# A change to a kernel

A Trainium2 kernel in Tile. Each change is traced through the code before it is run; then its result is given, and at the end why.

## The inputs

The reference program's inputs, by name, type and shape:

~~~text
L0_attn_hidden_states: float32 [32, 256, 128]
L0_attn_rel_pos: float32 [1]
L0_attn_Wq: float32 [128, 128]
L0_attn_Wk: float32 [128, 128]
L0_attn_Wv: float32 [128, 128]
L0_attn_Wo: float32 [128, 128]
L0_ffn_w_router: float32 [16, 128]
L0_ffn_gate_up_proj: float32 [16, 128, 512]
L0_ffn_down_proj: float32 [16, 256, 128]
L0_ffn_w_gate: float32 [256, 128]
L0_ffn_w_up: float32 [256, 128]
L0_ffn_w_down: float32 [128, 256]
L1_attn_Wq: float32 [128, 128]
L1_attn_bq: float32 [128]
L1_attn_Wk: float32 [128, 128]
L1_attn_bk: float32 [128]
L1_attn_Wv: float32 [128, 128]
L1_attn_bv: float32 [128]
L1_attn_Wo: float32 [128, 128]
L1_attn_bo: float32 [128]
L1_ffn_attention_mask: float32 [4, 1, 512, 512]
L1_ffn_position_ids: int32 [4, 512]
L1_ffn_router_w: float32 [128, 1]
L1_ffn_router_b: float32 [1]
L1_ffn_wq: float32 [128, 128]
L1_ffn_wk: float32 [128, 128]
L1_ffn_wv: float32 [128, 128]
L1_ffn_wo: float32 [128, 128]
L1_ffn_w1: float32 [128, 512]
L1_ffn_w2: float32 [512, 128]
L1_ffn_ln1: float32 [128]
L1_ffn_ln2: float32 [128]
~~~

## The kernel

This version passes the check below. Parts that the changes do not touch are left out, as marked.

~~~python
from contextlib import ExitStack, nullcontext
import numpy as np
import concourse.bass as bass
import concourse.tile as tile
from concourse import mybir
from concourse.bass import ds, ts
from concourse.masks import make_identity
from concourse._compat import with_exitstack
F32 = mybir.dt.float32
F32R = mybir.dt.float32r
I32 = mybir.dt.int32
U32 = mybir.dt.uint32
AF = mybir.ActivationFunctionType
ALU = mybir.AluOpType
AX = mybir.AxisListType
PSUM = bass.MemoryType.PSUM
DRAM = bass.MemoryType.DRAM
P = 128
B, L, DM = 32, 256, 128
NT = L // P
NTOK = B * L
NTT = NTOK // P
H0 = 8
H1 = 16
HD1 = DM // H1
E, FE = 16, 256
NSLOT = NTOK // P + E - 1
KTOP = 32
KC = KTOP - 1
NB_MASK = 4
GB = 4
NG = B // GB
F2 = 512
NFC = F2 // P
_COLS = [
# ... lines 36 to 39 left out
COL = {}
# ... lines 41 to 44 left out
NCOL = _at
# ... lines 46 to 72 left out
MAGIC = 12582912.0
INV2PI = float(1.0 / (2.0 * np.pi))
PI_A = 6.28125
PI_B = float(np.round((2.0 * np.pi - PI_A) * 2.0**20) / 2.0**20)
PI_C = float(2.0 * np.pi - PI_A - PI_B)
PI_MAX = 3.1415925
LOW = -3.0e38
class InOrder:
    def __init__(self, tc, engine):
        self.tc, self.engine, self.last = tc, engine, None
    def __getattr__(self, name):
        call = getattr(self.engine, name)
        def traced(*args, **kwargs):
            made = call(*args, **kwargs)
            ins = getattr(made, "ins", None)
            if ins is not None:
                if self.last is not None:
                    self.tc.add_manual_dep(ins, self.last.name, ORDER, reason="program order")
                self.last = ins
            return made
        return traced
class Engines:
    def __init__(self, tc, names):
        for name in ("tensor", "vector", "scalar", "gpsimd", "sync"):
            engine = getattr(tc.nc, name)
            setattr(self, name, InOrder(tc, engine) if name in names else engine)
ENG = ("tensor",)
ORDER = mybir.DependencyInfo(mybir.DependencyClass.NoSync, mybir.DependencyReason.SCHED_ONLY)
@with_exitstack
def seq_preln_kernel(ctx: ExitStack, tc: tile.TileContext, a: dict, out: bass.AP):
    nc = tc.nc
    const = ctx.enter_context(tc.tile_pool(name="const", bufs=1))
    keep = ctx.enter_context(tc.tile_pool(name="keep", bufs=1))
    dram = ctx.enter_context(tc.tile_pool(name="dram", bufs=1, space=DRAM))
    def loaded(name, src, shape, pool=const, eng=None):
        t = pool.tile(shape, F32, tag=name, name=name)
        (eng or nc.sync).dma_start(t, src)
        return t
    def fill(tag, shape, value):
        t = const.tile(shape, F32, tag=tag, name=tag)
        nc.gpsimd.memset(t, value)
        return t
    x = []
    for b in range(B):
        x.append(keep.tile([P, NT, DM], F32, tag=f"x{b}", name=f"x{b}"))
    def load_x(b):
        nc.sync.dma_start(x[b], a["x"][b].rearrange("(t p) d -> p t d", p=P))
    load_x(0)
    csts = [loaded("cst", a["cst"][:, :NCOL1], [P, NCOL1], eng=nc.scalar)]
    load_x(1)
    def col(name):
        at, n = COL[name]
        return csts[0][:, at : at + n] if at < NCOL1 else csts[1][:, at - NCOL1 : at - NCOL1 + n]
    ident = const.tile([P, P], F32, tag="ident", name="ident")
    make_identity(nc, ident)
    ones = fill("ones", [P, P], 1.0)
    neghalf = fill("neghalf", [P, 16], -0.5)
    def rsqrt(pool, src, eps, scale=None, dst=None):
        n = src.shape[1]
        ve = pool.tile([P, n], F32, tag=f"ve{n}", name="ve")
        if scale is None:
            nc.vector.tensor_scalar(ve, src, eps, None, ALU.add)
        else:
            nc.vector.tensor_scalar(ve, src, scale, eps, ALU.mult, ALU.add)
        rs = pool.tile([P, n], F32, tag=f"rs{n}", name="rs") if dst is None else dst
        nc.gpsimd.tensor_tensor(rs, ve, neghalf[:, :n], ALU.pow)
        return rs
    def normalised(dst, xb, mv, rs):
        for t in range(NT):
            nc.vector.tensor_scalar(
                dst[:, t, :], xb[:, t, :], mv[:, t, 0:1], rs[:, t : t + 1], ALU.subtract, ALU.mult
            )
    def layernorm(pool, xb, mv=None, rs=None):
        st = pool.tile([P, NT, 6], F32, tag="ln_st", name="ln_st")
        if mv is None:
            mv = pool.tile([P, NT, 2], F32, tag="ln_mv", name="ln_mv")
        for t in range(NT):
            nc.vector.bn_stats(st[:, t, :], xb[:, t, :])
            nc.vector.bn_aggr(mv[:, t, :], st[:, t, :])
        rs = rsqrt(pool, mv[:, :, 1], 1e-5, dst=rs)
        xh = pool.tile([P, NT, DM], F32, tag="ln_xh", name="ln_xh")
        normalised(xh, xb, mv, rs)
        return xh
    def transposed(pool, psum, src, tag):
        n = src.shape[1]
        pt = psum.tile([P, n, P], F32, tag="mm", name="pt")
        for t in range(n):
            nc.tensor.transpose(pt[:, t, :], src[:, t, :], ident)
        dst = pool.tile([P, n, P], F32, tag=tag, name=tag)
        nc.scalar.copy(dst, pt)
        return dst
    def flat(t):
        return t.rearrange("p a b -> p (a b)")
    x_d = dram.tile([NTOK, DM], F32, tag="x_d", name="x_d")
    y_d = dram.tile([NSLOT * P, DM], F32, tag="y_d", name="y_d")
    slot_i = keep.tile([P, NTT], I32, tag="slot_i", name="slot_i")
    with ExitStack() as layer0:
        wpool = layer0.enter_context(tc.tile_pool(name="w_l0", bufs=1))
        csts.append(loaded("cst0", a["cst"][:, NCOL1:], [P, NCOL - NCOL1], wpool, nc.scalar))
        wq0, wk0, wv0, wo0 = (loaded(n, a[n], [P, P], wpool, nc.scalar) for n in ("wq0", "wk0", "wv0", "wo0"))
        decay = wpool.tile([P, H0, 3 * P], F32, tag="decay", name="decay")
# ... lines 174 to 180 left out
        egu = wpool.tile([P, E, 2 * FE], F32, tag="egu", name="egu")
        edn = wpool.tile([P, E, 2, DM], F32, tag="edn", name="edn")
# ... lines 183 to 187 left out
        logits = wpool.tile([P, NTT, E], F32, tag="logits", name="logits")
        with ExitStack() as phase:
            pa = phase.enter_context(tc.tile_pool(name="pa", bufs=2))
            pa3 = phase.enter_context(tc.tile_pool(name="pa3", bufs=3))
            mm = phase.enter_context(tc.tile_pool(name="mm_a", bufs=3, space=PSUM))
            ps_s = phase.enter_context(tc.tile_pool(name="s_a", bufs=3, space=PSUM))
            ps_o = phase.enter_context(tc.tile_pool(name="o_a", bufs=2, space=PSUM))
            def retention(b):
                xh = layernorm(pa, x[b])
                xT = flat(transposed(pa, mm, xh, "xT"))
                pq = mm.tile([P, L], F32, tag="mm", name="pq")
                nc.tensor.matmul(pq, wq0, xT, start=True, stop=True)
                qT = pa.tile([P, L], F32, tag="qT", name="qT")
                nc.scalar.copy(qT, pq)
                qm = pa.tile([P, H0, L], F32, tag="qm", name="qm")
# ... lines 203 to 208 left out
                pk = mm.tile([P, L], F32, tag="mm", name="pk")
                nc.tensor.matmul(pk, wk0, xT, start=True, stop=True)
                kT = pa.tile([P, L], F32, tag="kT", name="kT")
                nc.scalar.copy(kT, pk)
                pv = mm.tile([P, NT, DM], F32, tag="mm", name="pv")
                for t in range(NT):
                    nc.tensor.matmul(pv[:, t, :], xT[:, ts(t, P)], wv0, start=True, stop=True)
                vm = pa.tile([P, NT, 2, DM], F32, tag="vm", name="vm")
# ... lines 217 to 223 left out
                po = ps_o.tile([P, L], F32, tag="o", name="po")
                for g in range(H0 // 2):
                    ws = []
                    for j in range(2):
                        h = 2 * g + j
                        s = ps_s.tile([P, 512], F32, tag="s", name="s")
                        nc.tensor.matmul(s[:, 0:L], kT[:, 0:P], qm[:, h, :], start=True, stop=True)
                        nc.tensor.matmul(s[:, L : L + P], kT[:, P:L], qm[:, h, P:L], start=True, stop=True)
                        w = pa3.tile([P, 3 * P], F32, tag="w", name="w")
# ... lines 233 to 238 left out
                oT = pa.tile([P, NT, P], F32, tag="oT", name="oT")
                nc.scalar.copy(flat(oT), po)
                py = mm.tile([P, NT, DM], F32, tag="mm", name="py")
# ... lines 242 to 244 left out
            def shared_expert(b):
# ... lines 246 to 248 left out
                pl = mm.tile([P, NT, E], F32, tag="mm", name="pl")
# ... lines 250 to 252 left out
                pg = mm.tile([P, 2, L], F32, tag="mm", name="pg")
                for c in range(2):
                    nc.tensor.matmul(pg[:, c, :], wg[:, ts(c, P)], flat(xT), start=True, stop=True)
                sg = pa.tile([P, 2, L], F32, tag="sg", name="sg")
                nc.scalar.activation(sg, pg, AF.Silu)
                pu = mm.tile([P, 2, L], F32, tag="mm", name="pu")
                for c in range(2):
                    nc.tensor.matmul(pu[:, c, :], wu[:, ts(c, P)], flat(xT), start=True, stop=True)
                h = pa.tile([P, 2, L], F32, tag="h", name="h")
                nc.vector.tensor_tensor(h, sg, pu, ALU.mult)
                py = mm.tile([P, NT, DM], F32, tag="mm", name="py2")
# ... lines 264 to 274 left out
        slot_tok = wpool.tile([P, NSLOT], I32, tag="slot_tok", name="slot_tok")
        slot_sc = wpool.tile([P, NSLOT], F32, tag="slot_sc", name="slot_sc")
        tile_e = wpool.tile([P, NSLOT], I32, tag="tile_e", name="tile_e")
        with ExitStack() as phase:
            pr = phase.enter_context(tc.tile_pool(name="pr", bufs=1))
            pr3 = phase.enter_context(tc.tile_pool(name="pr3", bufs=4))
            ps_r = phase.enter_context(tc.tile_pool(name="ps_r", bufs=1, space=PSUM))
            def big(tag):
                return pr.tile([P, NTT, E], F32, tag=tag, name=tag)
            def row(tag, n=NTT, dt=F32):
                return pr.tile([P, n], dt, tag=tag, name=tag)
            def over_e(t):
                return t.unsqueeze(2).to_broadcast([P, NTT, E])
            def over_t(t):
                return t.unsqueeze(1).to_broadcast([P, NTT, E])
# ... lines 290 to 300 left out
            p_in = ps_r.tile([P, NTT, E], F32, tag="p_in", name="p_in")
            p_all = ps_r.tile([P, NTT, E], F32, tag="p_all", name="p_all")
# ... lines 303 to 323 left out
            tiles = row("tiles", E)
# ... lines 325 to 347 left out
            past = pr.tile([P, NSLOT, E], F32, tag="past", name="past")
# ... lines 349 to 358 left out
            p_inv = ps_r.tile([P, 2, NSLOT], F32, tag="p_inv", name="p_inv")
            for t in range(NTT):
                rows = pr3.tile([P, P], F32, tag="rows", name="rows")
                nc.vector.tensor_scalar(rows, col("iota")[:, :P], rq[:, t : t + 1], None, ALU.is_equal)
                cols = pr3.tile([P, 2, NSLOT], F32, tag="cols", name="cols")
# ... lines 364 to 371 left out
        with ExitStack() as phase:
            pe = phase.enter_context(tc.tile_pool(name="pe", bufs=3))
            pe_in = phase.enter_context(tc.tile_pool(name="pe_in", bufs=8))
            mm = phase.enter_context(tc.tile_pool(name="mm_e", bufs=4, space=PSUM))
            ps_h = phase.enter_context(tc.tile_pool(name="h_e", bufs=2, space=PSUM))
            done = []
            for t in range(NSLOT):
                with tc.issue_after(done[t - 4]) if t >= 4 else nullcontext():
                    e = nc.tensor.value_load(tile_e[0:1, t : t + 1], min_val=0, max_val=E - 1)
                xg = pe_in.tile([P, DM], F32, tag="xg", name="xg")
# ... lines 382 to 385 left out
                xs = pe.tile([P, 1, DM], F32, tag="xs", name="xs")
                nc.vector.tensor_scalar(xs[:, 0, :], xg, slot_sc[:, t : t + 1], None, ALU.mult)
                xT = transposed(pe, mm, xs, "exT")
                ph = ps_h.tile([P, 2 * FE], F32, tag="ph", name="ph")
# ... lines 390 to 392 left out
                sg = pe.tile([P, FE], F32, tag="esg", name="esg")
                nc.scalar.activation(sg, ph[:, :FE], AF.Silu)
                h = pe.tile([P, 2, P], F32, tag="eh", name="eh")
                nc.vector.tensor_tensor(flat(h), sg, ph[:, FE:], ALU.mult)
                hT = transposed(pe, mm, h, "ehT")
                py = mm.tile([P, DM], F32, tag="mm", name="epy")
# ... lines 399 to 404 left out
                y = pe.tile([P, DM], F32, tag="ey", name="ey")
                nc.vector.tensor_copy(y, py)
                nc.sync.dma_start(y_d[ts(t, P), :], y)
    with ExitStack() as layer1:
        wpool = layer1.enter_context(tc.tile_pool(name="w_l1", bufs=1))
        wq1, wk1, wv1, wo1 = (loaded(n, a[n], [P, P], wpool) for n in ("wq1", "wk1", "wv1", "wo1"))
# ... lines 411 to 419 left out
        pos_i = wpool.tile([P, NB_MASK * NT], I32, tag="pos_i", name="pos_i")
        nc.sync.dma_start(pos_i, a["pos"])
        NP = NB_MASK * NT
        trig_d = dram.tile([NB_MASK * L, 12], F32, tag="trig_d", name="trig_d")
        with tc.tile_pool(name="pt", bufs=1) as pt:
            pos_f = pt.tile([P, NP], F32, tag="pos_f", name="pos_f")
            nc.vector.tensor_copy(pos_f, pos_i)
            ang, turns, red = (pt.tile([P, NP, 8], F32, tag=n, name=n) for n in ("ang", "turns", "red"))
            def per_pos(name):
                return col(name).unsqueeze(1).to_broadcast([P, NP, 8])
# ... lines 430 to 439 left out
            sc = pt.tile([P, NP, 8], F32, tag="sincos", name="sincos")
            nc.scalar.activation(sc, red, AF.Sin)
            trig = pt.tile([P, NP, 12], F32, tag="trig", name="trig")
            nc.vector.tensor_copy(trig[:, :, 0:4], sc[:, :, 4:8])
            nc.vector.tensor_scalar(trig[:, :, 4:8], sc[:, :, 0:4], -1.0, None, ALU.mult)
            nc.vector.tensor_copy(trig[:, :, 8:12], sc[:, :, 0:4])
            nc.sync.dma_start(trig_d.rearrange("(m p) c -> p m c", p=P), trig)
        pz = layer1.enter_context(tc.tile_pool(name="pz", bufs=1))
        pc = layer1.enter_context(tc.tile_pool(name="pc", bufs=2))
        pd = layer1.enter_context(tc.tile_pool(name="pd", bufs=1))
        ps_s = layer1.enter_context(tc.tile_pool(name="s_c", bufs=3, space=PSUM))
        mm = layer1.enter_context(tc.tile_pool(name="mm_c", bufs=1, space=PSUM))
        ps_o = layer1.enter_context(tc.tile_pool(name="o_c", bufs=1, space=PSUM))
        NKZ = 4
        kzs, vps, mzs, wsels = [], [], [], []
        for i in range(NKZ):
            kz = pz.tile([P, 4, 4, L], F32R, tag=f"kz{i}", name=f"kz{i}")
            nc.gpsimd.memset(kz.bitcast(F32), 0.0)
            nc.vector.tensor_copy(
                kz[96:P].rearrange("p j g t -> p (j g) t"),
                col("hot")[96:P].unsqueeze(2).to_broadcast([32, H1, L]),
            )
            kzs.append(kz)
        for i in range(2):
            vp = pz.tile([P, 32, 2, 32], F32, tag=f"vp{i}", name=f"vp{i}")
            nc.gpsimd.memset(vp, 0.0)
            for ab in range(2):
                nc.gpsimd.memset(vp[:, :, ab, 16 * ab + 8 : 16 * ab + 9], 1.0)
            vps.append(vp)
            mz = pz.tile([P, NT, P], F32R, tag=f"mz{i}", name=f"mz{i}")
            nc.gpsimd.memset(mz.bitcast(F32), 0.0)
            mzs.append(mz)
            w = pz.tile([P, H1, KTOP], F32, tag=f"wsel{i}", name=f"wsel{i}")
            nc.gpsimd.memset(w[:, :, KC:], 0.0)
            wsels.append(w)
        bo2 = pz.tile([P, DM], F32, tag="bo2", name="bo2")
        bvr = pz.tile([P, P], F32, tag="bvr", name="bvr")
        nc.vector.tensor_copy(bvr, bv1.to_broadcast([P, P]))
        pb = mm.tile([P, DM], F32, tag="mm", name="pb")
        nc.tensor.matmul(pb, bvr, wo1, start=True, stop=True)
        nc.vector.tensor_tensor(bo2, pb, bo1, ALU.add)
        mv2 = wpool.tile([P, NTT, 2], F32, tag="mv2", name="mv2")
        rs2 = wpool.tile([P, NTT], F32, tag="rs2", name="rs2")
        wcol = wpool.tile([P, NTT], F32, tag="wcol", name="wcol")
        up = wpool.tile([P, NTT], F32, tag="up", name="up")
        off = wpool.tile([P, NTT], F32, tag="off", name="off")
        st = [{} for _ in range(B // 2)]
        plan = []
        def put(slot, order, what, *args):
            plan.append((slot, order, len(plan), what, args))
        def gather(p):
            d = st[p]
            d["yg"] = pc.tile([P, 4, DM], F32, tag="yg", name="yg", bufs=1)
            for i in range(4):
                nc.gpsimd.indirect_dma_start(
                    out=d["yg"][:, i, :], out_offset=None, in_=y_d,
                    in_offset=bass.IndirectOffsetOnAxis(ap=slot_i[:, 4 * p + i : 4 * p + i + 1], axis=0),
                )
        def add_experts(p):
            for i in range(2):
                nc.gpsimd.tensor_tensor(x[2 * p + i], x[2 * p + i], st[p]["yg"][:, ts(i, 2), :], ALU.add)
        def stats(p):
            d = st[p]
            s6 = pc.tile([P, 4, 6], F32, tag="s6", name="s6", bufs=1)
            d["mv"] = pc.tile([P, 4, 2], F32, tag="mv", name="mv")
            for i in range(4):
                nc.vector.bn_stats(s6[:, i, :], x[2 * p + i // 2][:, i % 2, :])
                nc.vector.bn_aggr(d["mv"][:, i, :], s6[:, i, :])
            d["rs"] = rsqrt(pc, d["mv"][:, :, 1], 1e-5)
        def normal(p):
            d = st[p]
            d["xh"] = pc.tile([P, 4, DM], F32, tag="xh", name="xh", bufs=1)
            for i in range(4):
                nc.vector.tensor_scalar(
                    d["xh"][:, i, :], x[2 * p + i // 2][:, i % 2, :], d["mv"][:, i, 0:1], d["rs"][:, i : i + 1],
                    ALU.subtract, ALU.mult,
                )
            for b in (2 * p, 2 * p + 1):
                nc.gpsimd.tensor_tensor(x[b], x[b], bo2.unsqueeze(1).to_broadcast([P, NT, DM]), ALU.add)
        def turn(p):
            d = st[p]
            pt = mm.tile([P, 4, P], F32, tag="mm", name="pt")
            for i in range(4):
                nc.tensor.transpose(pt[:, i, :], d["xh"][:, i, :], ident)
            d["xT"] = pc.tile([P, 4 * P], F32, tag="xT", name="xT", bufs=1)
            nc.scalar.copy(d["xT"], flat(pt))
            d["qk"] = pc.tile([P, 2, 2 * L], F32, tag="qk", name="qk", bufs=1)
        def project(p, i):
            d = st[p]
            pq = mm.tile([P, 2 * L], F32, tag="mm", name="pq")
            nc.tensor.matmul(pq, (wq1, wk1)[i], d["xT"], start=True, stop=True)
            nc.scalar.activation(d["qk"][:, i, :], pq, AF.Identity, bias=(bq1, bk1)[i])
        def split(p):
            d = st[p]
            d["hi"] = pc.tile([P, 2, 2 * L], F32R, tag="hi", name="hi", bufs=1)
            d["lo"] = d["qk"].bitcast(F32R)
            nc.scalar.copy(d["hi"], d["qk"])
            nc.gpsimd.tensor_tensor(d["lo"], d["qk"], d["hi"].bitcast(F32), ALU.subtract)
        def move(b):
            d, bb = st[b // 2], b % 2
            qs = d["qs", bb] = pc.tile([P, 4, L], F32R, tag="qs", name="qs", bufs=NKZ)
            kz = d["kz", bb] = kzs[b % NKZ]
            hi, lo = (d[n].bitcast(F32)[:, :, ts(bb, L)] for n in ("hi", "lo"))
            for s, t in enumerate((hi, hi, lo)):
                nc.sync.dma_start(qs[ts(s, 32)].bitcast(F32), t[:, 0, :])
            for s, t in enumerate((hi, lo, hi)):
                for j in range(4):
                    nc.sync.dma_start(kz[ds(32 * s + HD1 * j, HD1), j].bitcast(F32), t[ts(j, 32), 1, :])
        def project_v(p):
            d = st[p]
            pv = mm.tile([P, 4, DM], F32, tag="mm", name="pv")
            for i in range(4):
                nc.tensor.matmul(pv[:, i, :], d["xT"][:, ts(i, P)], wv1, start=True, stop=True)
            vp = d["vp"] = vps[p % 2]
            for ab in range(2):
                nc.scalar.copy(
                    vp[:, :, ab, ds(16 * ab, HD1)],
                    pv.rearrange("p i (c a d) -> p (i c) a d", a=2, d=HD1)[:, :, ab, :],
                )
        def score_q(n):
            b, g, qt = n // 8, n % 8 // 2, n % 2
            d, bb = st[b // 2], b % 2
            if n % 8 == 0:
                d["mx", bb] = pc.tile([P, NT, H1], F32, tag="mx", name="mx")
            s = ps_s.tile([P, 4, L], F32, tag="s", name="s")
            for j in range(4):
                nc.tensor.matmul(
                    s[:, j, :], d["qs", bb][:96, g, ts(qt, P)], d["kz", bb][:96, j, g, :], start=True, stop=True
                )
            nc.vector.tensor_reduce(d["mx", bb][:, qt, ts(g, 4)], s, AX.X, ALU.max, negate=True)
        def maxima(b):
            mx, mz = st[b // 2]["mx", b % 2], mzs[b % 2]
            nc.vector.tensor_copy(mz[:, :, 96:112], mx)
            nc.vector.tensor_tensor(mz[:, :, 112:128], mx, mz[:, :, 96:112].bitcast(F32), ALU.subtract)
        def maxima_rows(b):
            d, bb, mz = st[b // 2], b % 2, mzs[b % 2]
            pt = mm.tile([P, NT, P], F32, tag="mm", name="pm")
            for t in range(NT):
                nc.tensor.transpose(pt[:, t, :], mz[:, t, :].bitcast(F32), ident)
            nc.scalar.copy(d["qs", bb][96:P], flat(pt)[96:P].unsqueeze(1).to_broadcast([32, 4, L]))
        def score_k(n):
            b, g, kt = n // 8, n % 8 // 2, n % 2
            d, bb = st[b // 2], b % 2
            s = ps_s.tile([P, 4, L], F32, tag="s", name="s")
            for j in range(4):
                nc.tensor.matmul(
                    s[:, j, :], d["kz", bb][:, j, g, ts(kt, P)], d["qs", bb][:, g, :], start=True, stop=True
                )
            d["pT", n] = pc.tile([P, 4, L], F32, tag="pT", name="pT", bufs=3)
            nc.scalar.activation(d["pT", n], s, AF.Exp, scale=HD1**-0.5)
        def values(n):
            b, g, kt = n // 8, n % 8 // 2, n % 2
            d, bb = st[b // 2], b % 2
            f, ab = g // 2, g % 2
            if n % 8 == 0:
                d["po", bb] = ps_o.tile([P, 2, L], F32, tag="o", name="po")
            pT = d.pop(("pT", n))
            for j in range(4):
                nc.tensor.matmul(
                    d["po", bb][ts(j, 32), f, :], d["vp"][:, (2 * bb + kt) * 8 + 4 * f + j, ab, :], pT[:, j, :],
                    start=ab == 0 and kt == 0, stop=ab == 1 and kt == 1,
                )
        def end_a(b):
            d, bb = st[b // 2], b % 2
            d["oS", bb] = pc.tile([P, 2, L], F32, tag="oS", name="oS", bufs=1)
            nc.scalar.copy(d["oS", bb], d["po", bb])
        def end_b(b):
            d, bb = st[b // 2], b % 2
            pt = mm.tile([P, NT, 2, P], F32, tag="mm", name="pt4")
            for t in range(NT):
                for f in range(2):
                    nc.tensor.transpose(pt[:, t, f, :], d["oS", bb][:, f, ts(t, P)], ident)
            heads = pt.rearrange("p t f (h w) -> p (t f h) w", w=16)
            rden = pc.tile([P, NT * H1], F32, tag="rden", name="rden", bufs=1)
            nc.vector.reciprocal(rden, heads[:, :, 8])
            d["oN", bb] = pc.tile([P, NT, DM], F32, tag="oN", name="oN", bufs=1)
            nc.vector.tensor_tensor(
                d["oN", bb].rearrange("p t (h d) -> p (t h) d", d=HD1), heads[:, :, :HD1],
                rden.unsqueeze(2).to_broadcast([P, NT * H1, HD1]), ALU.mult,
            )
        def end_c(b):
            d, bb = st[b // 2], b % 2
            d["oT", bb] = transposed(pc, mm, d["oN", bb], "oT")
        def end_d(b):
            d, bb = st[b // 2], b % 2
            py = mm.tile([P, NT, DM], F32, tag="mm", name="py")
            for t in range(NT):
                nc.tensor.matmul(py[:, t, :], d["oT", bb][:, t, :], wo1, start=True, stop=True)
            nc.vector.tensor_tensor(x[b], x[b], py, ALU.add)
        def weigh(b):
            s6 = pc.tile([P, NT, 6], F32, tag="s6b", name="s6", bufs=1)
# ... lines 631 to 634 left out
            for t in range(NT):
                at = b * NT + t
                junk = pc.tile([P, DM], F32, tag="junk", name="junk", bufs=1)
                nc.vector.scalar_tensor_tensor(
                    junk, x[b][:, t, :], mv2[:, at, 0:1], rw, ALU.subtract, ALU.mult,
                    accum_out=wcol[:, at : at + 1],
                )
        LAG = 11
        for p in range(B // 2):
# ... lines 644 to 648 left out
            put(at - 21, 6, turn, p)
            put(at - 20, 5, project, p, 0)
            put(at - 19, 5, project, p, 1)
            put(at - 18, 5, split, p)
            put(at - 13, 5, move, 2 * p)
            put(at - 5, 5, move, 2 * p + 1)
            put(at - 5, 5, project_v, p)
# ... lines 656 to 669 left out
        def unit(b0, nb, slot):
            d = {}
            tt = slice(b0 * NT, (b0 + nb) * NT)
            def deviations():
                rsqrt(pd, mv2[:, tt, 1], 1e-5, dst=rs2[:, tt])
            def weights():
                nc.vector.tensor_tensor(wcol[:, tt], wcol[:, tt], rs2[:, tt], ALU.mult)
                nc.vector.tensor_scalar(wcol[:, tt], wcol[:, tt], rb, None, ALU.add)
            def rows():
                pw = mm.tile([8, NT, P], F32, tag="mm", name="pw")
                by = wcol[:, tt].rearrange("p (b t) -> p b t", t=NT)
                for t in range(NT):
                    nc.tensor.transpose(pw[:nb, t, :], by[:, :, t], ident)
                d["w"] = pd.tile([8, L], F32, tag="wrow", name="wrow", bufs=2)
                nc.scalar.copy(d["w"][:nb], flat(pw)[:nb])
                d["v"] = pd.tile([8, KTOP], F32, tag="topv", name="topv")
                d["i"] = pd.tile([8, KTOP], U32, tag="topi", name="topi")
            def top8(r):
                at, w, v = ts(r, 8), d["w"][:nb], d["v"][:nb]
                nc.vector.max(v[:, at], w)
                nc.vector.max_index(d["i"][:nb, at], v[:, at], w)
                if r < KTOP // 8 - 1:
                    d["w"] = pd.tile([8, L], F32, tag="wrow", name="wrow", bufs=2)
                    nc.vector.match_replace(d["w"][:nb], v[:, at], w, LOW)
            def spread():
                thr_d = dram.tile([8, 1], F32, tag=f"thr_d{b0}", name="thr_d")
                nc.sync.dma_start(thr_d[:nb], d["v"][:nb, KC:])
                d["thr"] = pd.tile([P, 8], F32, tag="thr", name="thr", bufs=2)
                nc.sync.dma_start(d["thr"][:, :nb], thr_d.rearrange("b o -> o b")[:, :nb].to_broadcast([P, nb]))
                ti = pd.tile([8, KTOP], F32, tag="topf", name="topf")
                nc.vector.tensor_copy(ti[:nb], d["i"][:nb])
                eye = col("eye")[:nb, :nb].unsqueeze(2).to_broadcast([nb, nb, KTOP])
                d["z"] = pd.tile([8, 2, 8, KTOP], F32, tag="zz", name="zz")
                for i, src in enumerate((ti, d["v"])):
                    nc.vector.tensor_tensor(
                        d["z"][:nb, i, :nb], src[:nb].unsqueeze(1).to_broadcast([nb, nb, KTOP]), eye, ALU.mult
                    )
            def columns():
                pr = mm.tile([P, 8 * KTOP + 8], F32, tag="mm", name="pr")
                z = d["z"][:nb]
                nc.tensor.matmul(
                    pr[:, : nb * KTOP], ones[:nb], z[:, 0, :nb].rearrange("p b k -> p (b k)"), start=True, stop=True
                )
                ng = nb // GB
                for g in range(ng):
                    for i in range(2):
                        at = 8 * KTOP + 2 * i + g
                        nc.tensor.matmul(
                            pr[:, at : at + 1], z[:, i, ts(g, GB)].rearrange("p b k -> p (b k)"), ones[:nb, 0:1],
                            start=True, stop=True,
                        )
                d["sel"] = pd.tile([P, 8, NT, KTOP], F32, tag="sel", name="sel", bufs=2)
                for t in range(NT):
                    nc.vector.tensor_scalar(
                        d["sel"][:, :nb, t, :], pr[:, : nb * KTOP].rearrange("p (b k) -> p b k", k=KTOP),
                        col("token")[:, t : t + 1], None, ALU.is_equal,
                    )
                d["col"] = pd.tile([P, 2, 2], F32, tag="cols", name="cols", bufs=2)
                nc.vector.tensor_copy(
                    d["col"][:, :, :ng], pr[:, 8 * KTOP : 8 * KTOP + 4].rearrange("p (i g) -> p i g", g=2)[:, :, :ng]
                )
                d["idx"] = pd.tile([P, 2], I32, tag="idx", name="idx", bufs=2)
                g0 = b0 // GB
                nc.vector.tensor_tensor(
                    d["idx"][:, :ng], d["col"][:, 0, :ng], col("mrow")[:, g0 : g0 + ng], ALU.add
                )
                d["own"] = pd.tile([P, 2], F32, tag="own", name="own", bufs=2)
                nc.vector.tensor_scalar(
                    d["own"][:, :ng], d["col"][:, 0, :ng], col("valid")[:, 0:1], col("valid")[:, 1:2],
                    ALU.mult, ALU.add,
                )
            def rest():
                nc.vector.tensor_tensor(
                    up[:, tt].rearrange("p (b t) -> p b t", t=NT), wcol[:, tt].rearrange("p (b t) -> p b t", t=NT),
                    d["thr"][:, :nb].unsqueeze(2).to_broadcast([P, nb, NT]), ALU.is_le,
                )
                nc.vector.tensor_tensor(up[:, tt], up[:, tt], rs2[:, tt], ALU.mult)
                nc.vector.scalar_tensor_tensor(off[:, tt], mv2[:, tt, 0], -1.0, up[:, tt], ALU.mult, ALU.mult)
                nc.vector.tensor_scalar(up[:, tt], up[:, tt], 1.0, None, ALU.add)
# ... lines 749 to 755 left out
            put(slot + 14, 6, rest)
            for g in range(nb // GB):
                at = starts[-1] + 24 if starts else 0
                starts.append(max(at, slot + 14))
                group(b0 // GB + g, g, d, starts[-1])
        def group(g, gi, u, slot):
            d = {}
            bs = [GB * g + i for i in range(GB)]
            def mask_rows():
                d["m"] = pd.tile([P, L], F32, tag="mrows", name="mrows")
                d["t"] = pd.tile([P, 12], F32, tag="trows", name="trows")
                for dst, src in ((d["m"], a["mask"]), (d["t"], trig_d)):
                    nc.gpsimd.indirect_dma_start(
                        out=dst, out_offset=None, in_=src,
                        in_offset=bass.IndirectOffsetOnAxis(ap=u["idx"][:, gi : gi + 1], axis=0),
                    )
            def select():
                px = mm.tile([P, DM], F32, tag="mm", name="px")
                for t in range(NT):
                    for i, b in enumerate(bs):
                        nc.tensor.matmul(
                            px[ts(i, KTOP), :], u["sel"][:, GB * gi + i, t, :], x[b][:, t, :],
                            start=t == 0, stop=t == NT - 1,
                        )
                d["x"] = pd.tile([P, DM], F32, tag="xsel", name="xsel")
                nc.scalar.copy(d["x"], px)
            def sel_stats():
                s6 = pd.tile([P, 6], F32, tag="s6d", name="s6d")
                d["mv"] = pd.tile([P, 2], F32, tag="mvd", name="mvd")
                nc.vector.bn_stats(s6, d["x"])
                nc.vector.bn_aggr(d["mv"], s6)
                d["rs"] = rsqrt(pd, d["mv"][:, 1:2], 1e-5)
            def sel_normal():
                nc.vector.tensor_scalar(d["x"], d["x"], d["mv"][:, 0:1], d["rs"], ALU.subtract, ALU.mult)
                rms(d["x"])
            def rms(src):
                sq = pd.tile([P, DM], F32, tag="sq", name="sq")
                ss = pd.tile([P, 1], F32, tag="ss", name="ss")
                nc.vector.scalar_tensor_tensor(sq, src, 1.0, src, ALU.mult, ALU.mult, accum_out=ss)
                d["rr"] = rsqrt(pd, ss, 1e-6, 1.0 / DM)
            def gained(src, ln):
                d["hn"] = pd.tile([P, 1, DM], F32, tag="hn", name="hn")
                nc.vector.scalar_tensor_tensor(d["hn"][:, 0, :], src, d["rr"], ln, ALU.mult, ALU.mult)
            def hn_turn():
                d["hnT"] = transposed(pd, mm, d["hn"], "hnT")
            def mask_turn():
                nc.gpsimd.tensor_scalar(d["m"], d["m"], LOW, None, ALU.max)
                d["mT"] = transposed(pd, mm, d["m"].rearrange("p (t j) -> p t j", t=NT), "mT")
            def mask_cols():
                pm = mm.tile([P, KTOP], F32, tag="mm", name="pm")
                for t in range(NT):
                    for i in range(GB):
                        nc.tensor.matmul(
                            pm[ts(i, KTOP), :], d["mT"][:, t, ts(i, KTOP)], u["sel"][:, GB * gi + i, t, :],
                            start=t == 0, stop=t == NT - 1,
                        )
                d["ms"] = pd.tile([P, KTOP], F32, tag="msel", name="msel")
                nc.scalar.copy(d["ms"], pm)
            def qkv():
                pq = mm.tile([P, 3 * DM], F32, tag="mm", name="pqkv")
                nc.tensor.matmul(pq, d["hnT"][:, 0, :], wqkv2, start=True, stop=True)
                d["v"] = pd.tile([P, DM], F32, tag="vsel", name="vsel")
                nc.scalar.copy(d["v"], pq[:, 2 * DM :])
                d["r"] = pd.tile([P, 2, DM], F32, tag="rope", name="rope")
                d["side"] = pd.tile([P, 2 * H1, 2, 4], F32, tag="side", name="side")
# ... lines 821 to 832 left out
            def qk_turn():
                pt = mm.tile([P, 2, P], F32, tag="mm", name="pt2")
                for i in range(2):
                    nc.tensor.transpose(pt[:, i, :], d["r"][:, i, :], ident)
                d["kT"] = pd.tile([P, P], F32, tag="kTs", name="kTs")
                nc.scalar.copy(d["kT"], pt[:, 1, :])
                d["qm"] = pd.tile([P, 4, P], F32, tag="wide", name="qms", bufs=2)
                for j in range(4):
                    nc.scalar.activation(d["qm"][:, j, :], pt[:, 0, :], AF.Copy, scale=col("hm4")[:, j : j + 1])
            def sel_scores():
                d["s"] = pd.tile([P, H1, KTOP], F32, tag="wide", name="ssel", bufs=2)
                for half in range(2):
                    ps = ps_s.tile([P, 2, 4, P], F32, tag="s", name="ps")
# ... lines 846 to 858 left out
                top = d["top"] = pd.tile([P, H1], F32, tag="tops", name="tops")
# ... lines 860 to 863 left out
            def sel_exp():
                w = wsels[gi]
                nc.scalar.activation(w[:, :, :KC], d["s"][:, :, :KC], AF.Exp)
                d["wT"] = pd.tile([P, H1, KTOP], F32, tag="wide", name="wTs", bufs=2)
                nc.vector.transpose(flat(d["wT"]), flat(w))
                den = pd.tile([P, H1], F32, tag="dens", name="dens")
                nc.vector.tensor_reduce(den, w[:, :, :KC], AX.X, ALU.add)
                d["rden"] = pd.tile([P, H1], F32, tag="rdens", name="rdens")
                nc.vector.reciprocal(d["rden"], den)
            def sel_values():
                raw = pd.tile([P, DM], F32, tag="oraw", name="oraw")
                for half in range(2):
                    ps = ps_s.tile([P, 2, 512], F32, tag="s", name="pv")
# ... lines 877 to 886 left out
                d["o"] = pd.tile([P, 1, DM], F32, tag="osel", name="osel")
# ... lines 888 to 891 left out
            def o_turn():
                d["oT"] = transposed(pd, mm, d["o"], "oTs")
            def o_out():
                py = mm.tile([P, DM], F32, tag="mm", name="py")
                nc.tensor.matmul(py, d["oT"][:, 0, :], wo2, start=True, stop=True)
                d["x1"] = pd.tile([P, DM], F32, tag="x1s", name="x1s")
                nc.vector.tensor_tensor(d["x1"], d["x"], py, ALU.add)
                rms(d["x1"])
            def ffn_in():
                ph = mm.tile([P, NFC, P], F32, tag="mm", name="ph")
                for c in range(NFC):
                    nc.tensor.matmul(ph[:, c, :], w1[:, ts(c, P)], d["hnT"][:, 0, :], start=True, stop=True)
                d["h"] = pd.tile([P, NFC, P], F32, tag="wide", name="hs", bufs=2)
                nc.scalar.activation(d["h"], ph, AF.Gelu_apprx_tanh)
            def ffn_out():
                py = mm.tile([P, DM], F32, tag="mm", name="py")
                for c in range(NFC):
                    nc.tensor.matmul(py, d["h"][:, c, :], w2[:, c, :], start=c == 0, stop=c == NFC - 1)
                d["proc"] = pd.tile([P, DM], F32, tag="procs", name="procs")
                nc.vector.tensor_tensor(d["proc"], d["x1"], py, ALU.add)
                nc.vector.tensor_scalar(d["proc"], d["proc"], u["col"][:, 1, gi : gi + 1], None, ALU.mult)
                d["back"] = pd.tile([P, L], F32, tag="back", name="back")
                nc.vector.tensor_scalar(d["back"], col("iota"), u["own"][:, gi : gi + 1], None, ALU.is_equal)
            def passing(i):
                b = bs[i]
                z = d["z", i] = pd.tile([P, NT, DM], F32, tag="z", name="z", bufs=2)
                for t in range(NT):
                    at = b * NT + t
                    nc.gpsimd.tensor_scalar(
                        z[:, t, :], x[b][:, t, :], up[:, at : at + 1], off[:, at : at + 1], ALU.mult, ALU.add
                    )
            def finish(i):
                b = bs[i]
                pz2 = mm.tile([P, NT, DM], F32, tag="mm", name="pz2")
                for t in range(NT):
                    nc.tensor.matmul(
                        pz2[:, t, :], d["back"][ts(i, KTOP), ts(t, P)], d["proc"][ts(i, KTOP), :], start=True, stop=True
                    )
                nc.vector.tensor_tensor(d["z", i], d["z", i], pz2, ALU.add)
                nc.sync.dma_start(out[b].rearrange("(t p) d -> p t d", p=P), d["z", i])
            steps = [
                (0, mask_rows), (1, select), (2, sel_stats), (4, sel_normal), (5, mask_turn),
# ... lines 934 to 937 left out
            for at, f in steps:
                put(slot + at, 6, f)
            for i in range(GB):
                put(slot + 29 + i, 6, passing, i)
                put(slot + 30 + i, 6, finish, i)
        starts = []
        for b0, nb in ((0, 8), (8, 8), (16, 4), (20, 4), (24, 4), (28, 4)):
            unit(b0, nb, 8 * (b0 + nb - 1) + 7 + LAG + 6)
        plan.sort(key=lambda e: e[:3])
        nc = Engines(tc, ENG)
        for _, _, _, what, args in plan:
            what(*args)
def kernel(**inputs):
    import concourse.bacc as bacc
    from concourse.bass_utils import run_bass_kernel_spmd as run
    def g(name):
        return np.asarray(inputs[name])
    def t(name):
        return np.ascontiguousarray(g(name).T)
    small, decay = constants()
    chan = np.arange(DM).reshape(4, 4, HD1)
    jdg = chan.transpose(1, 2, 0).reshape(-1)
    fcad = chan.reshape(2, 2, 4, HD1).transpose(0, 2, 1, 3).reshape(-1)
    pos = g("L1_ffn_position_ids")[:, :L].reshape(NB_MASK * NT, P).T
    arrays = {
        "x": g("L0_attn_hidden_states"),
        "cst": small, "decay": decay,
        "wq0": g("L0_attn_Wq"), "wk0": g("L0_attn_Wk"), "wv0": g("L0_attn_Wv"), "wo0": g("L0_attn_Wo"),
        "wr": t("L0_ffn_w_router"), "wg": t("L0_ffn_w_gate"), "wu": t("L0_ffn_w_up"), "wd": t("L0_ffn_w_down"),
        "egu": g("L0_ffn_gate_up_proj"), "edn": g("L0_ffn_down_proj"),
        "wq1": t("L1_attn_Wq")[:, jdg], "wk1": t("L1_attn_Wk")[:, jdg],
        "wv1": t("L1_attn_Wv")[:, fcad], "wo1": t("L1_attn_Wo")[fcad],
        "bq1": g("L1_attn_bq")[jdg, None], "bk1": g("L1_attn_bk")[jdg, None],
        "bv1": g("L1_attn_bv")[fcad, None], "bo1": g("L1_attn_bo")[None],
        "mask": g("L1_ffn_attention_mask")[:, 0, :L, :L].reshape(NB_MASK * L, L), "pos": pos,
        "rw": g("L1_ffn_router_w").reshape(1, DM), "rb": g("L1_ffn_router_b").reshape(1, 1),
        "wqkv2": np.concatenate([g("L1_ffn_wq"), g("L1_ffn_wk"), g("L1_ffn_wv")], 1),
        "wo2": g("L1_ffn_wo"), "w1": g("L1_ffn_w1"), "w2": g("L1_ffn_w2"),
        "ln1": g("L1_ffn_ln1")[None], "ln2": g("L1_ffn_ln2")[None],
    }
    arrays = {f"in_{k}": np.ascontiguousarray(v) for k, v in arrays.items()}
    nc = bacc.Bacc("TRN2", target_bir_lowering=False, num_devices=1)
    aps = {
        k[3:]: nc.dram_tensor(k, v.shape, mybir.dt.from_np(v.dtype), kind="ExternalInput").ap()
        for k, v in arrays.items()
    }
    out = nc.dram_tensor("out", [B, L, DM], F32, kind="ExternalOutput").ap()
    with tile.TileContext(nc) as tc:
        seq_preln_kernel(tc, aps, out)
    return run(nc, [arrays], core_ids=[0]).results[0]["out"]
~~~

## The check

Each version is built for the chip and then run in the instruction-level simulator with its race detector on. The run must end, and the outputs must be finite and agree with the reference within bounds. A version can fail by a data race, a semaphore race, a deadlock, NaN or inf, wrong values, a read of memory that it has not written, or a refusal by the build. The simulator fills memory that was never written with NaN and refuses most reads of bytes that still belong to an earlier tile. Tile gives a tile its slot at its first write; tiles of one tag take their slots in the order in which the code first writes them, while other ready work may be reordered; a deadlock over slots is found when the kernel is built.

## Change 1, to the kernel above

~~~diff
--- before.py
+++ after.py
@@ -96,7 +96,6 @@
         for name in ("tensor", "vector", "scalar", "gpsimd", "sync"):
             engine = getattr(tc.nc, name)
             setattr(self, name, InOrder(tc, engine) if name in names else engine)
-ENG = ("tensor",)
 ORDER = mybir.DependencyInfo(mybir.DependencyClass.NoSync, mybir.DependencyReason.SCHED_ONLY)
 @with_exitstack
 def seq_preln_kernel(ctx: ExitStack, tc: tile.TileContext, a: dict, out: bass.AP):
@@ -153,12 +152,12 @@
         xh = pool.tile([P, NT, DM], F32, tag="ln_xh", name="ln_xh")
         normalised(xh, xb, mv, rs)
         return xh
-    def transposed(pool, psum, src, tag):
+    def transposed(pool, psum, src, tag, bufs=None):
         n = src.shape[1]
         pt = psum.tile([P, n, P], F32, tag="mm", name="pt")
         for t in range(n):
             nc.tensor.transpose(pt[:, t, :], src[:, t, :], ident)
-        dst = pool.tile([P, n, P], F32, tag=tag, name=tag)
+        dst = pool.tile([P, n, P], F32, tag=tag, name=tag, bufs=bufs)
         nc.scalar.copy(dst, pt)
         return dst
     def flat(t):
@@ -461,7 +460,7 @@
             )
             kzs.append(kz)
         for i in range(2):
-            vp = pz.tile([P, 32, 2, 32], F32, tag=f"vp{i}", name=f"vp{i}")
+            vp = pz.tile([P, 16, 2, 32], F32, tag=f"vp{i}", name=f"vp{i}")
             nc.gpsimd.memset(vp, 0.0)
             for ab in range(2):
                 nc.gpsimd.memset(vp[:, :, ab, 16 * ab + 8 : 16 * ab + 9], 1.0)
@@ -521,9 +520,9 @@
             pt = mm.tile([P, 4, P], F32, tag="mm", name="pt")
             for i in range(4):
                 nc.tensor.transpose(pt[:, i, :], d["xh"][:, i, :], ident)
-            d["xT"] = pc.tile([P, 4 * P], F32, tag="xT", name="xT", bufs=1)
+            d["xT"] = pc.tile([P, 4 * P], F32, tag="xT", name="xT", bufs=2)
             nc.scalar.copy(d["xT"], flat(pt))
-            d["qk"] = pc.tile([P, 2, 2 * L], F32, tag="qk", name="qk", bufs=1)
+            d["qk"] = pc.tile([P, 2, 2 * L], F32, tag="qk", name="qk", bufs=2)
         def project(p, i):
             d = st[p]
             pq = mm.tile([P, 2 * L], F32, tag="mm", name="pq")
@@ -531,7 +530,7 @@
             nc.scalar.activation(d["qk"][:, i, :], pq, AF.Identity, bias=(bq1, bk1)[i])
         def split(p):
             d = st[p]
-            d["hi"] = pc.tile([P, 2, 2 * L], F32R, tag="hi", name="hi", bufs=1)
+            d["hi"] = pc.tile([P, 2, 2 * L], F32R, tag="hi", name="hi", bufs=2)
             d["lo"] = d["qk"].bitcast(F32R)
             nc.scalar.copy(d["hi"], d["qk"])
             nc.gpsimd.tensor_tensor(d["lo"], d["qk"], d["hi"].bitcast(F32), ALU.subtract)
@@ -545,16 +544,16 @@
             for s, t in enumerate((hi, lo, hi)):
                 for j in range(4):
                     nc.sync.dma_start(kz[ds(32 * s + HD1 * j, HD1), j].bitcast(F32), t[ts(j, 32), 1, :])
-        def project_v(p):
-            d = st[p]
-            pv = mm.tile([P, 4, DM], F32, tag="mm", name="pv")
-            for i in range(4):
-                nc.tensor.matmul(pv[:, i, :], d["xT"][:, ts(i, P)], wv1, start=True, stop=True)
-            vp = d["vp"] = vps[p % 2]
+        def project_v(b):
+            d, bb = st[b // 2], b % 2
+            pv = mm.tile([P, NT, DM], F32, tag="mm", name="pv")
+            for t in range(NT):
+                nc.tensor.matmul(pv[:, t, :], d["xT"][:, ts(2 * bb + t, P)], wv1, start=True, stop=True)
+            vp = d["vp", bb] = vps[b % 2]
             for ab in range(2):
                 nc.scalar.copy(
                     vp[:, :, ab, ds(16 * ab, HD1)],
-                    pv.rearrange("p i (c a d) -> p (i c) a d", a=2, d=HD1)[:, :, ab, :],
+                    pv.rearrange("p t (c a d) -> p (t c) a d", a=2, d=HD1)[:, :, ab, :],
                 )
         def score_q(n):
             b, g, qt = n // 8, n % 8 // 2, n % 2
@@ -596,7 +595,7 @@
             pT = d.pop(("pT", n))
             for j in range(4):
                 nc.tensor.matmul(
-                    d["po", bb][ts(j, 32), f, :], d["vp"][:, (2 * bb + kt) * 8 + 4 * f + j, ab, :], pT[:, j, :],
+                    d["po", bb][ts(j, 32), f, :], d["vp", bb][:, 8 * kt + 4 * f + j, ab, :], pT[:, j, :],
                     start=ab == 0 and kt == 0, stop=ab == 1 and kt == 1,
                 )
         def end_a(b):
@@ -619,7 +618,7 @@
             )
         def end_c(b):
             d, bb = st[b // 2], b % 2
-            d["oT", bb] = transposed(pc, mm, d["oN", bb], "oT")
+            d["oT", bb] = transposed(pc, mm, d["oN", bb], "oT", 1)
         def end_d(b):
             d, bb = st[b // 2], b % 2
             py = mm.tile([P, NT, DM], F32, tag="mm", name="py")
@@ -646,13 +645,14 @@
             put(at - 31, 5, add_experts, p)
             put(at - 27, 5, stats, p)
             put(at - 24, 5, normal, p)
-            put(at - 21, 6, turn, p)
-            put(at - 20, 5, project, p, 0)
-            put(at - 19, 5, project, p, 1)
-            put(at - 18, 5, split, p)
+            put(at - 19, 6, turn, p)
+            put(at - 18, 6, project, p, 0)
+            put(at - 17, 6, project, p, 1)
+            put(at - 16, 6, split, p)
             put(at - 13, 5, move, 2 * p)
             put(at - 5, 5, move, 2 * p + 1)
-            put(at - 5, 5, project_v, p)
+            put(at + 4, 5, project_v, 2 * p)
+            put(at + 12, 5, project_v, 2 * p + 1)
         for n in range(8 * B):
             put(n, 0, score_q, n)
             put(n + LAG, 1, score_k, n)
@@ -698,44 +698,38 @@
                 nc.sync.dma_start(d["thr"][:, :nb], thr_d.rearrange("b o -> o b")[:, :nb].to_broadcast([P, nb]))
                 ti = pd.tile([8, KTOP], F32, tag="topf", name="topf")
                 nc.vector.tensor_copy(ti[:nb], d["i"][:nb])
-                eye = col("eye")[:nb, :nb].unsqueeze(2).to_broadcast([nb, nb, KTOP])
-                d["z"] = pd.tile([8, 2, 8, KTOP], F32, tag="zz", name="zz")
-                for i, src in enumerate((ti, d["v"])):
-                    nc.vector.tensor_tensor(
-                        d["z"][:nb, i, :nb], src[:nb].unsqueeze(1).to_broadcast([nb, nb, KTOP]), eye, ALU.mult
-                    )
+                d["z"] = pd.tile([8, 8, KTOP], F32, tag="zz", name="zz")
+                nc.vector.tensor_tensor(
+                    d["z"][:nb, :nb], ti[:nb].unsqueeze(1).to_broadcast([nb, nb, KTOP]),
+                    col("eye")[:nb, :nb].unsqueeze(2).to_broadcast([nb, nb, KTOP]), ALU.mult,
+                )
             def columns():
                 pr = mm.tile([P, 8 * KTOP + 8], F32, tag="mm", name="pr")
-                z = d["z"][:nb]
+                z = d["z"][:nb, :nb]
                 nc.tensor.matmul(
-                    pr[:, : nb * KTOP], ones[:nb], z[:, 0, :nb].rearrange("p b k -> p (b k)"), start=True, stop=True
+                    pr[:, : nb * KTOP], ones[:nb], z.rearrange("p b k -> p (b k)"), start=True, stop=True
                 )
                 ng = nb // GB
                 for g in range(ng):
-                    for i in range(2):
-                        at = 8 * KTOP + 2 * i + g
-                        nc.tensor.matmul(
-                            pr[:, at : at + 1], z[:, i, ts(g, GB)].rearrange("p b k -> p (b k)"), ones[:nb, 0:1],
-                            start=True, stop=True,
-                        )
+                    at = 8 * KTOP + g
+                    nc.tensor.matmul(
+                        pr[:, at : at + 1], z[:, ts(g, GB)].rearrange("p b k -> p (b k)"), ones[:nb, 0:1],
+                        start=True, stop=True,
+                    )
                 d["sel"] = pd.tile([P, 8, NT, KTOP], F32, tag="sel", name="sel", bufs=2)
                 for t in range(NT):
                     nc.vector.tensor_scalar(
                         d["sel"][:, :nb, t, :], pr[:, : nb * KTOP].rearrange("p (b k) -> p b k", k=KTOP),
                         col("token")[:, t : t + 1], None, ALU.is_equal,
                     )
-                d["col"] = pd.tile([P, 2, 2], F32, tag="cols", name="cols", bufs=2)
-                nc.vector.tensor_copy(
-                    d["col"][:, :, :ng], pr[:, 8 * KTOP : 8 * KTOP + 4].rearrange("p (i g) -> p i g", g=2)[:, :, :ng]
-                )
+                d["col"] = pd.tile([P, 2], F32, tag="cols", name="cols", bufs=2)
+                nc.vector.tensor_copy(d["col"][:, :ng], pr[:, 8 * KTOP : 8 * KTOP + ng])
                 d["idx"] = pd.tile([P, 2], I32, tag="idx", name="idx", bufs=2)
                 g0 = b0 // GB
-                nc.vector.tensor_tensor(
-                    d["idx"][:, :ng], d["col"][:, 0, :ng], col("mrow")[:, g0 : g0 + ng], ALU.add
-                )
+                nc.vector.tensor_tensor(d["idx"][:, :ng], d["col"][:, :ng], col("mrow")[:, g0 : g0 + ng], ALU.add)
                 d["own"] = pd.tile([P, 2], F32, tag="own", name="own", bufs=2)
                 nc.vector.tensor_scalar(
-                    d["own"][:, :ng], d["col"][:, 0, :ng], col("valid")[:, 0:1], col("valid")[:, 1:2],
+                    d["own"][:, :ng], d["col"][:, :ng], col("valid")[:, 0:1], col("valid")[:, 1:2],
                     ALU.mult, ALU.add,
                 )
             def rest():
@@ -770,15 +764,23 @@
                         in_offset=bass.IndirectOffsetOnAxis(ap=u["idx"][:, gi : gi + 1], axis=0),
                     )
             def select():
-                px = mm.tile([P, DM], F32, tag="mm", name="px")
+                px = mm.tile([P, DM + 1], F32, tag="mm", name="px")
                 for t in range(NT):
                     for i, b in enumerate(bs):
                         nc.tensor.matmul(
-                            px[ts(i, KTOP), :], u["sel"][:, GB * gi + i, t, :], x[b][:, t, :],
+                            px[ts(i, KTOP), :DM], u["sel"][:, GB * gi + i, t, :], x[b][:, t, :],
+                            start=t == 0, stop=t == NT - 1,
+                        )
+                for t in range(NT):
+                    for i, b in enumerate(bs):
+                        nc.tensor.matmul(
+                            px[ts(i, KTOP), DM:], u["sel"][:, GB * gi + i, t, :], wcol[:, b * NT + t : b * NT + t + 1],
                             start=t == 0, stop=t == NT - 1,
                         )
                 d["x"] = pd.tile([P, DM], F32, tag="xsel", name="xsel")
-                nc.scalar.copy(d["x"], px)
+                nc.scalar.copy(d["x"], px[:, :DM])
+                d["w"] = pd.tile([P, 1], F32, tag="wsel", name="wsel", bufs=2)
+                nc.scalar.copy(d["w"], px[:, DM:])
             def sel_stats():
                 s6 = pd.tile([P, 6], F32, tag="s6d", name="s6d")
                 d["mv"] = pd.tile([P, 2], F32, tag="mvd", name="mvd")
@@ -909,7 +911,7 @@
                     nc.tensor.matmul(py, d["h"][:, c, :], w2[:, c, :], start=c == 0, stop=c == NFC - 1)
                 d["proc"] = pd.tile([P, DM], F32, tag="procs", name="procs")
                 nc.vector.tensor_tensor(d["proc"], d["x1"], py, ALU.add)
-                nc.vector.tensor_scalar(d["proc"], d["proc"], u["col"][:, 1, gi : gi + 1], None, ALU.mult)
+                nc.vector.tensor_scalar(d["proc"], d["proc"], d["w"], None, ALU.mult)
                 d["back"] = pd.tile([P, L], F32, tag="back", name="back")
                 nc.vector.tensor_scalar(d["back"], col("iota"), u["own"][:, gi : gi + 1], None, ALU.is_equal)
             def passing(i):
@@ -944,7 +946,7 @@
         for b0, nb in ((0, 8), (8, 8), (16, 4), (20, 4), (24, 4), (28, 4)):
             unit(b0, nb, 8 * (b0 + nb - 1) + 7 + LAG + 6)
         plan.sort(key=lambda e: e[:3])
-        nc = Engines(tc, ENG)
+        nc = Engines(tc, ("tensor", "vector", "scalar", "gpsimd", "sync"))
         for _, _, _, what, args in plan:
             what(*args)
 def kernel(**inputs):
~~~

### Trace

**Step 1. Hunks in order.**
- `ENG` is removed.
- `transposed` takes `bufs=None` and passes it to the destination tile.
- `vp` goes from `[P, 32, 2, 32]` to `[P, 16, 2, 32]`, two tiles.
- `xT`, `qk` and `hi` go from one slot to two.
- `project_v` is now per batch `b`: `pv` is `[P, NT, DM]`, and the target is `vps[b % 2]` under key `d["vp", bb]`.
- `values` reads `d["vp", bb][:, 8*kt + 4*f + j, ab, :]`.
- `end_c` asks for one `oT` slot.
- `turn`, two `project` and `split` move to `at - 19` .. `at - 16`, order 6. `project_v` goes to `at + 4` and `at + 12`.
- `spread` and `columns`: `zz` loses its value half, `cols` becomes `[P, 2]`, and `idx` and `own` read it.
- `select`: `px` becomes `[P, DM + 1]`, with a second matmul set on `wcol` and a new tile `wsel`. `ffn_out` scales by `d["w"]`.
- The plan runs with all five engines wrapped by `InOrder`.

**Step 2. Names.** The printed use of `ENG` was `Engines(tc, ENG)`, now replaced by a literal tuple. `nc = Engines(...)` rebinds the variable that the closures read, as before. `ORDER` remains. The other `transposed` calls now pass `bufs=None`; every sized call passes an integer, and None reads as "pool default".

**Step 3. Shapes of `vp`.** `pv.rearrange("p t (c a d) -> p (t c) a d", a=2, d=8)` gives t=2, c=8, so 16 rows, matching `vp`. The read index is 0 at kt=f=j=0 and 8+4+3 = 15 at the end. The old index at bb=0 was kt*8+4f+j, the same layout. `xT` slices are `ts(2*bb + t, P)`: 0, 1 for even b and 2, 3 for odd, out of four. The ones columns at 8 and 24 lie outside the written `ds(16*ab, 8)`, so the memset survives.

**Step 4. Is `vps[b % 2]` overwritten too early?** The line that puts `values` is left out. `project_v(b)` is at 8b+4 (at+4 for 2p, at+12 = 8(2p+1)+4 for odd), taking `at` as 16p. The last `score_k` of b-2 is at 8(b-2)+7+11 = 8b+2. `pT` has three slots, and the unit starts at the last score plus LAG+6, after `end_a` .. `weigh`; both suit `values` one or two slots behind `score_k`, so at 8b+3 or 8b+4 with an early order. That precedes order 5 at 8b+4. The first use by b cannot come before 8b+11, when its `score_k` runs. Tile tracks the write after read on the tile itself. The printed lines show no inversion, though the margin is thin.

**Step 5. `xT` slots.** `xT(p)` is first written at 16p-19 and last read by `project_v(2p+1)` at 16p+12. `turn(p+2)` writes at 16p+32-19 = 16p+13, one slot after. For p=0: write -19, read until 12, reuse at 13. For p=13: last read 220, reuse by p=15 at 221. With one slot this would cycle; `bufs=2` covers it.

**Step 6. `qk` and `hi`.** `qk` is written at 16p-18; as `lo` it is read by `move(2p+1)` at 16p-5. `qk(p+2)` is written at 16p+14 and `hi(p+2)` at 16p+16. Both are free. `split` at 16p-16 still precedes `move(2p)` at 16p-13. `xh` is read at 16p-19 and rewritten by `normal(p+1)` at 16p-8.

**Step 7. `kz` and `qs`.** `move(b)` is at 8b-13 for both parities, and the last `score_k` of b-4 is at 8b-14. Four of each suffice in program order.

**Step 8. Does strict order on every engine create a slot cycle?** A cycle needs a tile's last access written in code after the first write of its replacement.
- `mm` has one slot. Printed users such as `turn`, `project`, `project_v`, `rows`, `columns`, `select`, `end_b`, `end_d` and `finish` drain it inside their own function.
- `s` is drained inside `score_q` and `score_k`; `sel_scores` and `sel_values` are partly left out.
- `wrow`: `top8(1)` needs the first slot, last read by `match_replace` in `top8(0)`, earlier.
- `oS`, `oN` and `oT` live a few slots within an 8-slot period, so one `oT` slot is enough.
- `z`: `finish(0)` at 30, `passing(2)` at 31, two slots.

Groups start at 94, 118, 158, 182, 206, 230, 254, 286, never closer than 24. `own` from unit 0 is last read near 118+28 = 146, before unit 2's `columns` near 188; unit 1's near 210, before unit 3's near 220. The offsets of several middle steps, of `gather` and of `end_*` are left out; `rs1`, shared by `rs` and `rr`, depends on them. No printed line yields a cycle.

**Step 9. The new matmuls in `select`.** The `px` row is 516 bytes, in one bank. For quadrant i, t=0 starts and t=1 accumulates over `:DM`; only then does the second loop start at column DM. The PSUM page of the Trainium skill says a starting matmul clears written-bits over bank × quadrant and leaves the data. The `:DM` sums are finished by then, so losing their bits is harmless. Column DM has t=0 start and t=1 add, with no other start in that quadrant between them. Different i use different quadrants. Interleaving the two loops would have been wrong; the code does not do so.

**Step 10. Is `wcol` final, and equal to the old weight?** `weights()` scales `wcol[:, tt]` and adds `rb`; `rows` transposes that result, and the top values come from it. `select` runs at slot+15 or later, after `rest`, which reads it. `sel` is one-hot on the token index `col("token")` per t, so the sum gives `wcol` at the chosen token, equal to the old `d["v"]` entry. Row 31 carries a finite value and is dropped by `own` as before. Operands are SBUF fp32, output PSUM, and ScalarE copies it out; all legal.

**Step 11. `wsel` lifetime.** It is written at start+1 and read in `ffn_out`, before start+29. The next group writes at +25, the one after at +49. Two slots cover this. Group `d` is a separate dict, so unit key `"w"` does not clash.

**Step 12. `columns`.** Columns 256 and 257 are written for ng=2, only 256 for ng=1, and the copy reads `8*KTOP : 8*KTOP + ng`. `z[:, ts(g, GB)]` gives 4×32 = 128 columns, legal. `idx`, `own` read `:ng` only.

**Step 13. Space.** Per partition: xT +2048, qk +4096, hi +4096, vp -8192, oT -1024, zz -1024. The sum is 0; `wsel` adds two small slots. The total cannot be formed, since the constant columns are left out.

**Step 14. Weighing.** No printed line gives a fault. The riskiest new access is `project_v` writing `vps[b % 2]` while b-2 may still be read; the plan position 8b+4, order 5, behind the last `values` closes it. Next is `xT` reuse at 16p+13 against 16p+12, closed by `bufs=2`. If something fails, a slot cycle under full program order through left-out steps is likeliest, then space. The forecast is a pass.

Verdict before the run: it passes the check (chance of passing: 82 in 100).

### Result

The version passed the check.

## Why change 1 passed

A near version deadlocked:

~~~text
DeadlockException: Deadlock detected!
Tile xT_8312 (needed by I-8313, InstTensorCopy from kernel.py::86) is waiting for a slot of tag 'xT' (without tag= or offset=, a tile's tag is its name) of pool 'pc' (bufs=2); all of that tag's slots are held by xT_8050, xT_8135.
Tile pv_8333 (needed by I-8334, InstMatmult from kernel.py::86) is waiting for a slot of tag 'mm' of pool 'mm_c' (bufs=1); all of that tag's slots are held by pt_8307.
If the tiles on a line above must be live at the same time, raise bufs= for their tag or give some of them another tag.
  line 987, in kernel: with tile.TileContext(nc) as tc:
~~~

From that version to this one:

~~~diff
--- before.py
+++ after.py
@@ -646,8 +646,8 @@
             put(at - 27, 5, stats, p)
             put(at - 24, 5, normal, p)
-            put(at - 21, 6, turn, p)
-            put(at - 20, 5, project, p, 0)
-            put(at - 19, 5, project, p, 1)
-            put(at - 18, 5, split, p)
+            put(at - 19, 6, turn, p)
+            put(at - 18, 6, project, p, 0)
+            put(at - 17, 6, project, p, 1)
+            put(at - 16, 6, split, p)
             put(at - 13, 5, move, 2 * p)
             put(at - 5, 5, move, 2 * p + 1)
~~~

The narrow place is the reuse of the two `xT` slots. With `at` taken as 16p (its line is left out; only the step of 16 matters), `project_v(2p+1)` at 16p+12 is the last reader of `xT(p)`. The third tile, `xT(p+2)`, is first written by `nc.scalar.copy(d["xT"], flat(pt))` in `turn(p+2)`. `put(at - 19, 6, turn, p)` places that at 16p+13, one position later. For p=0 that is read 12, reuse 13.

The near version had `put(at - 21, 6, turn, p)`, so `turn(p+2)` stood at 16p+11, before the read at 12. The message shows the cycle. `xT_8312`, needed by the copy I-8313, finds both slots held by `xT_8050` and `xT_8135`. `pv_8333`, needed by the matmul I-8334, finds the single `mm` slot held by `pt_8307`, which is freed only after that copy. The missing read of the oldest `xT` is likely the matmul into `pv_8333`. So `bufs=2` alone does not protect.

The deciding rule comes from the text of the check and the message: slots of a tag are taken in code order, and a slot is freed only after its tile's last access. Before change 1, `project_v(p)` at `at - 5` read `xT(p)` before `turn(p+1)` at 16p-5, because order 5 precedes order 6; one slot was enough. The near deadlock was found at build, so nothing reached a chip.

The trace in hindsight. The forecast was right. Step 5 decided it: last read at 16p+12, reuse at 16p+13, checked for p=0 and for p=13 (220 against 221). Step 5's "`bufs=2` covers it" and step 14's "closed by `bufs=2`" name half the protection: the near version deadlocked with `bufs=2`, and the move to `at - 19` supplied the other half. Step 14 ranked `vps` above this narrower place. Steps 4 and 8 rested on left-out positions of `values`, `end_*` and middle group steps, and step 13 formed no total. The build and run settle for this version that the slots make no cycle and that space suffices.

To carry over. When a tile's last reader is moved later in a software-pipelined plan, compare its plan position with the first write of the tile that is `bufs` trips ahead, and check whether the reader needs a PSUM slot that the writer's source still holds.
